# A change to a kernel

A Trainium2 kernel in raw Bass for eight cores. Each change is traced through the code before it is run; then its result is given, and at the end why.

## The inputs

From the reference program:

~~~python
kernel_name = 'mk_recurrent_d1_jaxref_1024_29ab9c'
~~~

The reference program's inputs, by name, type and shape, before any split over the cores:

~~~text
L0_attn_x: float32 [8, 2048, 1024]
L0_attn_win_f: float32 [4096, 1024]
L0_attn_wconv_f: float32 [2048, 1, 4]
L0_attn_bconv_f: float32 [2048]
L0_attn_wx_f: float32 [96, 2048]
L0_attn_wdt_f: float32 [2048, 64]
L0_attn_bdt_f: float32 [2048]
L0_attn_Alog_f: float32 [2048, 16]
L0_attn_Dp_f: float32 [2048]
L0_attn_wout_f: float32 [1024, 2048]
L0_attn_win_b: float32 [4096, 1024]
L0_attn_wconv_b: float32 [2048, 1, 4]
L0_attn_bconv_b: float32 [2048]
L0_attn_wx_b: float32 [96, 2048]
L0_attn_wdt_b: float32 [2048, 64]
L0_attn_bdt_b: float32 [2048]
L0_attn_Alog_b: float32 [2048, 16]
L0_attn_Dp_b: float32 [2048]
L0_attn_wout_b: float32 [1024, 2048]
L0_attn_wproj: float32 [1024, 2048]
L0_attn_bproj: float32 [1024]
L0_ffn_W1: float32 [4096, 1024]
L0_ffn_b1: float32 [4096]
L0_ffn_W2: float32 [1024, 4096]
L0_ffn_b2: float32 [1024]
~~~

## The kernel

This version passes the check below. Parts that the changes do not touch are left out, as marked.

~~~python
import math
from collections import defaultdict
from contextlib import ExitStack
import numpy as np
import concourse.bass as bass
import concourse.mybir as mybir
from concourse.bass_utils import run_bass_kernel_spmd
F32 = mybir.dt.float32
BF16 = mybir.dt.bfloat16
AF = mybir.ActivationFunctionType
ALU = mybir.AluOpType
AX = mybir.AxisListType.X
P = 128
T, D, E, NS, RK, FF = 2048, 1024, 2048, 16, 64, 4096
TC = 512
NCH = T // TC
NET = E // P
NKD = D // P
NFT = FF // P
GN = 4
NG = NS // GN
NSTEP = 2 * NCH * NET
# ... lines 23 to 27 left out
NQ = 56
FARAWAY = 1e36
YB, MU, MC, MB = 4, 5, 6, 7
def info(s):
    j, et = divmod(s, NET)
# ... lines 33 to 40 left out
def carried(s):
    return s < NSTEP and info(s)[0] % NCH != 0
def carry_out(s):
    return info(s)[0] % NCH != NCH - 1
def fix_no(s):
# ... lines 46 to 51 stand in the diff
    return MC if s <= NSTEP - LEAD + 2 else MU
WSEQ = [("u", a) for a in range(NET)] + [("z", 0)]
for _s in range(NSTEP):
    WSEQ += [("u", a) for a in u_tiles(_s)]
    if _s + 1 < NSTEP:
        WSEQ.append(("z", _s + 1))
# ... lines 58 to 64 left out
    j, et, fwd, c, half = info(idx)
# ... lines 66 to 91 left out
        self.out_no = {}
        self.G = -1
# ... lines 94 to 328 left out
def build_program():
# ... lines 330 to 334 left out
    for s_ in "fb":
# ... lines 336 to 341 left out
        din(f"alog_{s_}", (P, NET * NS))
# ... lines 343 to 348 left out
    def scr(name, shape):
        return nc.dram_tensor(name, list(shape), BF16, kind="Internal").ap()
    winq = scr("winq", (2, 2 * NET, P, D))
    diagq = scr("diagq", (2 * NET, P, 640))
    bc_scr = scr("bc_scr", (4, NS * TC))
    y_scr = scr("y_scr", (2 * NET, P, T))
    wp_scr = scr("wp_scr", (NKD, P, 2 * NET, P))
# ... lines 356 to 362 stand in the diff
            return ctx.enter_context(nc.sbuf_tensor(name, [rows, cols], dt))
        def sem(name):
            return ctx.enter_context(nc.semaphore(name))
        def sems(name, k):
# ... lines 367 to 375 stand in the diff
            c_done, gated, capped, total_done, product_done = (
                sem(n) for n in ("consts_set", "stats_done", "normed", "diag_done", "a_done",
                                 "cb2_done", "du_done", "diagB0_done", "scanned", "c_done", "gated",
                                 "capped", "total_done", "product_done"))
        far_set, b_done, pc_done, acar_done, carry_added, zeroed = (
            sem(n) for n in ("far_set", "b_done", "pc_done", "acar_done", "carry_added",
                             "zeroed"))
        ld_const, ld_alog, ld_id, ld_wx, ld_wdt = (
            sem(n) for n in ("ld_const", "ld_alog", "ld_id", "ld_wx", "ld_wdt"))
        ld_x = sems("ld_x", 10)
        st_diag = sems("st_diag", 12)
        ld_w0 = sems("ld_w0_", NET)
        ld_win, ld_winc, st_win = sems("ld_win", 3), sems("ld_winc", 3), sems("st_win", 3)
        st_cast = sems("st_cast", 8)
        ld_slab, ld_slabc = sems("ld_slab", 2), sems("ld_slabc", 2)
# ... lines 391 to 397 stand in the diff
        st_ev = sems("st_ev", 2)
        ld_gx, st_out = sems("ld_gx", 3), sems("st_out", 3)
        ld_half = st_diag[0:4]
        xn = sb("xn", NKD * T)
        Bsl = sb("Bsl", 5 * GN * TC)
        Csl = sb("Csl", 5 * GN * TC)
# ... lines 404 to 411 left out
        duT = sb("duT", 2 * TC)
        hb = sb("hb", 4 * GN * TC)
        hcar = sb("hcar", NET * NS, F32)
        acx = sb("acx", 2 * NS, F32)
        acar = sb("acar", 2 * NS)
# ... lines 417 to 427 left out
        ident = sb("ident", P)
# ... lines 429 to 437 left out
        ps = ctx.enter_context(nc.psum_tensor("ps", [P, 8 * TC], F32))
# ... lines 439 to 444 left out
        bT = gacc[:, 0:4 * NS]
        def bank(i):
            return ps[:, i * TC:(i + 1) * TC]
        def ring(t, n, k):
            return t[:, (n % k) * TC:(n % k + 1) * TC]
# ... lines 450 to 459 left out
        def win_sl(i):
            if i < 10:
                return Bsl[:, i * D:(i + 1) * D]
            if i < NET:
                return Csl[:, (i - 10) * D:(i - 9) * D]
# ... lines 465 to 468 left out
        def hb_sl(G):
            return hb[:, (G % 4) * 2048:(G % 4 + 1) * 2048]
        def hb_half(G, p_):
            return hb_sl(G)[:, p_ * 1024:(p_ + 1) * 1024]
        def ring5(t, q):
            return t[:, (q % 5) * 2048:(q % 5 + 1) * 2048]
        def diagB_sl(j, g):
# ... lines 476 to 486 stand in the diff
            return acar[:, s % 2 * NS:s % 2 * NS + NS]
# ... lines 488 to 496 left out
        def out_x(n):
            if n < 3 * NKD:
                return ring(xo, n, 3)
# ... lines 500 to 502 left out
            return xn[:, dm * T + 3 * TC:dm * T + 4 * TC]
# ... lines 504 to 515 stand in the diff
            uses[bk] += 1
            turn[what] = (bk, uses[bk])
# ... lines 518 to 523 left out
            bk, k = turn[what]
            e.wait_ge(free[bk], k)
# ... lines 526 to 536 stand in the diff
            w, m = divmod(i, 64)
            return 96 * w + (m + 1 if m < 32 else 32 + 2 * (m - 31))
        def tensor_program(pe):
            def project(kind, idx, bk):
# ... lines 541 to 549 left out
                for k in range(NKD):
                    mm = pe.matmul(out=bank(bk), lhsT=win_sl(i)[:, k * P:(k + 1) * P],
                                   rhs=xn_sl(k, c), start=(k == 0), stop=(k == NKD - 1))
                mm.then_inc(full[bk], 1)
            def turn_x(i, bk):
                pe.wait_ge(normed, i + 1)
                take(pe, bk, ("turn", i))
                pb = bank(bk).bitcast(BF16)
                for k in range(NKD):
                    tr = pe.transpose(out=pb[:, k * P:(k + 1) * P],
                                      in_=xnt(i)[:, k * P:(k + 1) * P], identity=ident[:])
                tr.then_inc(full[bk], 1)
            def convolve(a, bk):
# ... lines 563 to 572 left out
                for sft in range(4):
# ... lines 574 to 578 left out
                    mm = pe.matmul(out=o, lhsT=dg, rhs=i, start=(sft == 0),
                                   stop=(sft == 3 and not halo))
                    if halo and sft > 0:
# ... lines 582 to 586 left out
                        mm = pe.matmul(out=o, lhsT=dg, rhs=i, start=False, stop=(sft == 3))
                mm.then_inc(full[bk], 1)
            def dt_b_c(j, bk):
# ... lines 590 to 593 left out
                for et in range(NET):
                    mm = pe.matmul(out=bank(bk)[0:96, :], lhsT=wx[:, et * 96:(et + 1) * 96],
                                   rhs=ring(uring, j * NET + et, UR), start=(et == 0),
                                   stop=(et == NET - 1))
                mm.then_inc(full[bk], 1)
            def delta_in(s):
# ... lines 600 to 605 left out
                pe.matmul(out=bank(bk), lhsT=wdt[:, et * P:(et + 1) * P],
                          rhs=ring(dbc, j, 2)[0:RK, :], start=True, stop=True).then_inc(full[bk], 1)
            def times_b(G):
                s, g = divmod(G, NG)
                if s >= NSTEP:
                    return
                j, et = divmod(s, NET)
                cr = carried(s)
                if g == 0:
                    taken_out(pe, "duT", s)
                if et == 0:
                    if j == 0:
                        pe.wait_ge(diagB0_done, g + 1)
                    else:
                        pe.wait_ge(ld_D[g % 2], d_turn(j, g))
                if G >= 1:
                    pe.wait_ge(scanned, 2 * G - 1)
                else:
                    pe.wait_ge(free[0], uses[0])
                    pe.wait_ge(free[1], uses[1])
                if cr and g == 0:
                    pe.wait_ge(acar_done, fix_no(s) + 1)
                for k in range(4):
                    for n in range(2):
                        i = 2 * k + n
                        mm = pe.matmul(out=ps[:, n * TC + k * P:n * TC + (k + 1) * P],
                                       lhsT=ring(duT, s, 2)[:, k * P:(k + 1) * P],
                                       rhs=diagB_sl(j, g)[:, i * P:(i + 1) * P],
                                       start=(k == 0), stop=(k == 3 and not cr))
                if cr:
                    for n in range(2):
                        t0 = n * TC + first(s)
                        a0 = GN * g + n
# ... lines 639 to 644 stand in the diff
                pb = bank(MU).bitcast(BF16)
                for k in range(4):
                    tr = pe.transpose(out=pb[:, k * P:(k + 1) * P],
                                      in_=ring(du, s, 2)[:, k * P:(k + 1) * P], identity=ident[:])
                if j is not None:
                    taken_out(pe, "dbc", j)
                    for k in range(4):
                        tr = pe.transpose(out=pb[:, TC + k * 96:TC + (k + 1) * 96],
                                          in_=ring(dbc, j, 2)[0:96, k * P:(k + 1) * P],
                                          identity=ident[0:96, 0:96])
                tr.then_inc(full[MU], 1)
            def sum_states(G):
                s, g = divmod(G, NG)
                if g == 0:
                    pe.wait_ge(ld_dd[s % 2], 16 * (s // 2 + 1))
                    if s >= 1:
# ... lines 661 to 668 stand in the diff
                mm.then_inc(y_summed, 1)
            def units(s, g):
                for what, *v in plan.units[s, g]:
                    if what == "wp":
# ... lines 673 to 677 left out
                        for k in range(NKD):
                            o = k * TC + (et % 4) * P
                            q = h_ * 8192 + k * D + hf * TC
                            mm = pe.matmul(out=bank(MB), lhsT=slab_sl(i)[:, o:o + P],
                                           rhs=big[:, q:q + TC], start=(k == 0),
                                           stop=(k == NKD - 1))
                        mm.then_inc(full[MB], 1)
                    elif what == "ffn1":
# ... lines 686 to 689 left out
                        for k in range(NKD):
                            o = k * TC + (ft % 4) * P
                            mm = pe.matmul(out=bank(MB), lhsT=slab_sl(i)[:, o:o + P],
                                           rhs=xn_sl(k, c), start=(k == 0), stop=(k == NKD - 1))
                        mm.then_inc(full[MB], 1)
                    elif what == "ffn2":
# ... lines 696 to 701 left out
                        for ft in range(8 * part, 8 * part + 8):
                            mm = pe.matmul(out=bank(MB), lhsT=slab_sl(i)[:, ft * P:(ft + 1) * P],
                                           rhs=ring(big, ft, NFT), start=(ft == 0),
                                           stop=(ft == NFT - 1))
                        if part == 3:
                            mm.then_inc(full[MB], 1)
                    elif what == "out":
# ... lines 709 to 716 left out
                        for k in range(8 * part, 8 * part + 8):
                            mm = pe.matmul(out=bank(bk), lhsT=slab_sl(i)[:, k * P:(k + 1) * P],
                                           rhs=ring(big, k, 32), start=(k == 0), stop=(k == 31))
                        if part == 3:
                            mm.then_inc(full[bk], 1)
# ... lines 722 to 724 left out
                    elif what == "half":
# ... lines 726 to 730 left out
                        for k in range(8 * part, 8 * part + 8):
                            mm = pe.matmul(out=bank(MB), lhsT=half_sl(dm)[:, k * P:(k + 1) * P],
                                           rhs=ring(big, k, 32), start=(k == 0),
                                           stop=(k == NET - 1))
                        if part == 1:
                            mm.then_inc(full[MB], 1)
# ... lines 737 to 765 left out
            times_b(0)
            delta_in(1)
            for s in range(NSTEP):
# ... lines 769 to 777 left out
                times_b(G0 + 1)
                units(s, 0)
                if s >= 1:
                    sum_states(G0 - 1)
                if s + 2 < NSTEP:
# ... lines 783 to 788 stand in the diff
                for a, bk in zip(us, (MU, MB)):
                    project("u", a, bk)
# ... lines 791 to 795 left out
                times_b(G0 + 3)
# ... lines 797 to 804 left out
                times_b(G0 + 4)
# ... lines 806 to 809 left out
            for dm in range(NKD):
# ... lines 811 to 815 left out
                if dm == 2:
                    pe.wait_ge(scanned, 2 * NSTEP * NG)
                take(pe, bk, ("last", dm))
                for k in range(NET):
# ... lines 820 to 824 left out
                    mm = pe.matmul(out=bank(bk), lhsT=half_sl(m)[:, k * P:(k + 1) * P], rhs=r,
                                   start=(k == 0), stop=(k == NET - 1))
                mm.then_inc(full[bk], 1)
# ... lines 828 to 832 left out
        def scalar_program(act):
            def rstd(c):
                act.wait_ge(stats_done, 8 * c + 8 + c)
                r = lnst[:, 96 + 4 * c:100 + 4 * c]
                act.activation(out=r, in_=mv[:, 8 * c + 1:8 * c + 8:2], func=AF.Ln,
                               bias=cst[:, 0:1]).then_inc(rstd_done, 1)
                act.wait_ge(rstd_done, 2 * c + 1)
                act.activation(out=r, in_=r, func=AF.Exp, scale=-0.5).then_inc(rstd_done, 1)
            def put_x(i):
                bk = turn["turn", i][0]
                complete(act, "turn", i)
                act.activation(out=xn[:].rearrange("p (k t) -> p k t", k=NKD)
                               [:, :, i * P:(i + 1) * P],
                               in_=bank(bk).bitcast(BF16).rearrange("p (k t) -> p k t", k=NKD),
                               func=AF.Copy).then_inc(free[bk], 1)
            def put_u(a):
# ... lines 849 to 853 left out
                op = act.activation(out=ring(uraw, a, 2), in_=bank(bk), func=AF.Copy)
                if j % NCH != NCH - 1:
                    src = bank(bk)[:, TC - 3:TC] if fwd else bank(bk)[:, 0:3]
                    op = act.activation(out=tail_sl(j, et), in_=src, func=AF.Copy)
                op.then_inc(free[bk], 1)
            def silu_u(a):
# ... lines 860 to 862 left out
                if a >= UR:
                    act.wait_ge(dskipped, a - UR + 1)
                    act.wait_ge(du_done, a - UR + 1)
                act.activation(out=ring(uring, a, UR), in_=bank(bk), func=AF.Silu,
                               bias=cb[:, half * 32 + et:half * 32 + et + 1]).then_inc(free[bk], 1)
            def silu_z(s):
# ... lines 869 to 872 left out
                act.activation(out=ring(zb, s, 2), in_=bank(bk), func=AF.Silu) \
                    .then_inc(free[bk], 1)
            def put_dbc(j):
                bk = turn["dbc", j][0]
                complete(act, "dbc", j)
                if j >= 1:
                    complete(act, "delta", j * NET - 1 - NET if j > 1 else 0)
# ... lines 880 to 893 stand in the diff
                                   in_=pb[:, TC:TC + 4 * 96].rearrange("p (k n) -> p k n", k=4)
                                   [:, :, RK:RK + NS], func=AF.Copy).then_inc(bT_done, 1)
                act.activation(out=ring(duT, s, 2), in_=pb[:, 0:TC], func=AF.Copy).then_inc(free[MU], 1)
            def delta_exp(s):
# ... lines 898 to 900 left out
                if s >= 1:
                    act.wait_ge(delta_done, s)
                if 2 <= s < NQ + 2:
                    act.activation(out=spe[:], in_=bank(bk), func=AF.Exp,
# ... lines 905 to 909 left out
                act.activation(out=bank(bk), in_=bank(bk), func=AF.Relu, scale=-1.0,
                               bias=cb2[:, half * NET + et:half * NET + et + 1]) \
                    .then_inc(relu_done, 1)
                act.wait_ge(relu_done, s + 1 if s < 2 else s - NQ + 1)
                act.activation(out=spe[:], in_=bank(bk), func=AF.Exp, scale=-1.0,
                               bias=cst[:, 3:4]).then_inc(free[bk], 1)
            def delta_ln(s):
                if 2 <= s < NQ + 2:
                    act.wait_ge(capped, s - 1)
# ... lines 919 to 922 left out
                if carried(s):
                    t0 = first(s)
                    act.activation(out=dt0[:, s % 3:s % 3 + 1], in_=spe[:, t0:t0 + 1],
                                   func=AF.Ln, bias=1.0).then_inc(dt0_done, 1)
                act.activation(out=ring(delta, s, 3), in_=spe[:], func=AF.Ln, bias=1.0) \
                    .then_inc(delta_done, 1)
            def carry_factor(s):
                j, et, fwd, c, half = info(s)
                k = fix_no(s)
                act.wait_ge(dt0_done, k + 1)
                if k >= 2:
                    act.wait_ge(acar_done, k - 1)
                act.activation(out=acx_sl(s), in_=A_sb[:, half * 256 + et * NS:
                                                       half * 256 + (et + 1) * NS],
                               func=AF.Exp, scale=dt0[:, s % 3:s % 3 + 1]).then_inc(acx_done, 1)
            def decay(G, p_):
                s, g = divmod(G, NG)
                if s >= NSTEP:
                    return
                j, et, fwd, c, half = info(s)
# ... lines 943 to 965 stand in the diff
                    complete(act, *unit)
                    if what in ("wp", "ffn2"):
# ... lines 968 to 970 left out
                    if what == "wp":
                        op = act.activation(out=ring(ev, n, 2), in_=bank(MB), func=AF.Copy)
                    elif what == "ffn1":
                        c, ft = v
                        op = act.activation(out=ring(big, ft, NFT), in_=bank(MB), func=AF.Relu,
                                            bias=bcols[:, ft:ft + 1])
                    elif what == "ffn2":
                        c, dm = v
                        op = act.activation(out=ring(ev, n, 2), in_=bank(MB), func=AF.Silu,
                                            bias=bcols[:, NFT + dm:NFT + dm + 1])
                    else:
                        dm = v[0]
                        op = act.activation(out=part_sl(dm), in_=bank(MB), func=AF.Identity,
                                            bias=bcols[:, NFT + NKD + dm:NFT + NKD + dm + 1])
                    op.then_inc(free[MB], 1)
            def sweep(s, slot):
                for what, *v in plan.sweep[s, slot]:
                    if what == "abs":
# ... lines 989 to 991 left out
                        act.activation(out=q_sl(i), in_=q_sl(i), func=AF.Abs,
                                       accum_out=gacc[:, 32 * w + m:32 * w + m + 1]) \
                            .then_inc(swept, 1)
                    elif what == "scale":
# ... lines 996 to 1000 left out
                        act.activation(out=q_sl(i), in_=q_sl(i), func=AF.Identity,
                                       scale=gacc[:, 68 + w:69 + w], bias=cst[:, 1:2]) \
                            .then_inc(swept, 1)
                    elif what == "sign":
                        m = v[0]
                        i = m // 32 * 64 + 32 + m % 32
                        act.wait_ge(swept, swept_by(i) - 1)
                        if m >= 2:
                            act.wait_ge(st_q[m % 2], 16 * (m // 2))
                        act.activation(out=qout[:, (i % 2) * D:(i % 2 + 1) * D], in_=q_sl(i),
                                       func=AF.Sign, bias=cst[:, 2:3]).then_inc(swept, 1)
# ... lines 1012 to 1025 left out
            act.activation(out=A_sb[:], in_=A_sb[:], func=AF.Exp).then_inc(a_exp, 1)
# ... lines 1027 to 1044 left out
            decay(0, 0)
            decay(1, 0)
# ... lines 1047 to 1049 left out
            for s in range(NSTEP):
# ... lines 1051 to 1055 left out
                decay(G0, 1)
# ... lines 1057 to 1064 left out
                if s in (1, 2):
                    rstd(s + 1)
                    for i in range(4 * s + 4, 4 * s + 8):
# ... lines 1068 to 1079 stand in the diff
                decay(G0 + 2, 1)
                evac(s, "1b")
# ... lines 1082 to 1085 left out
                if s + 2 < NSTEP:
                    delta_ln(s + 2)
                    if carried(s + 2):
                        carry_factor(s + 2)
                sweep(s, "2")
                decay(G0 + 4, 0)
                keep_carry(G0 + 2)
                decay(G0 + 3, 1)
                evac(s, "2")
                if jd is not None and jd < 2 * NCH - 1:
# ... lines 1096 to 1101 stand in the diff
                for i in range(4 * c, 4 * c + 4):
                    dve.wait_ge(ld_x[i % 10], 16 * (i // 10 + 1))
# ... lines 1104 to 1113 left out
                dve.wait_ge(rstd_done, 2 * c + 2)
# ... lines 1115 to 1125 left out
            def diag(i):
# ... lines 1127 to 1130 left out
                dve.tensor_mul(out=diag_sl(i).rearrange("p (k t) -> p k t", k=5),
                               in0=ident[:].unsqueeze(1).broadcast_to([P, 5, P]),
                               in1=cw[:, i * 5:(i + 1) * 5].unsqueeze(2)
                               .broadcast_to([P, 5, P])).then_inc(diag_done, 1)
            def diag_b0(g):
                complete(dve, "u", 2 * g + 1)
                dve.tensor_mul(
                    out=diagB_sl(0, g).rearrange("p (k n t) -> p k n t", k=4, n=2),
                    in0=ident[:].unsqueeze(1).unsqueeze(1).broadcast_to([P, 4, 2, P]),
                    in1=bT.rearrange("p (k n) -> p k n", k=4)[:, :, GN * g:GN * g + 2]
                    .unsqueeze(3).broadcast_to([P, 4, 2, P])).then_inc(diagB0_done, 1)
            def delta_u(s):
                dve.wait_ge(delta_done, s + 1)
                taken_out(dve, "conv", s)
                dve.tensor_mul(out=ring(du, s, 2), in0=ring(delta, s, 3), in1=ring(uring, s, UR)) \
                    .then_inc(du_done, 1)
            def scan(G, p_):
                s, g = divmod(G, NG)
                h = hb_half(G, p_)
                a = ps[:, p_ * 1024:(p_ + 1) * 1024]
# ... lines 1151 to 1171 stand in the diff
                if s % NET == 0:
                    dve.wait_ge(ld_C[q % 5], 16 * (q // 5 + 1))
                dve.tensor_mul(out=hb_half(G, 1), in0=hb_half(G, 1),
                               in1=ring5(Csl, q)[:, 1024:2048]).then_inc(c_done, 1)
            def gate(s):
                dve.wait_ge(y_summed, NG * s + NG)
# ... lines 1178 to 1180 left out
                dve.tensor_mul(out=ring(yb, s, 2), in0=bank(YB), in1=ring(zb, s, 2)) \
                    .then_inc(gated, 1)
            def cap(s):
                taken_out(dve, "delta", s)
                dve.tensor_scalar(out=spe[:], in0=spe[:], scalar1=math.exp(SPCAP), scalar2=None,
                                  op0=ALU.min).then_inc(capped, 1)
            def out_add(n, bk):
# ... lines 1188 to 1192 left out
                dve.tensor_add(out=out_x(n), in0=bank(bk).bitcast(BF16)[:, 0:TC], in1=out_x(n)) \
                    .then_inc(free[bk], 1)
            def units(s, g):
                for what, *v in plan.units[s, g]:
                    if what == "tail":
# ... lines 1198 to 1202 left out
                        dve.scalar_tensor_tensor(
                            out=ring(pst, n, 3), in0=bank(bk),
                            scalar=bcols[:, NFT + NKD + dm:NFT + NKD + dm + 1],
                            in1=ring(gst, n, 3), op0=ALU.add, op1=ALU.mult).then_inc(free[bk], 1)
# ... lines 1207 to 1209 left out
            def total(s, slot):
                for what, *v in plan.sweep[s, slot]:
                    if what == "total":
                        w = v[0]
                        dve.wait_ge(swept, swept_by(64 * w + 31))
# ... lines 1215 to 1235 left out
            dve.wait_ge(a_exp, 1)
# ... lines 1237 to 1256 left out
            dve.wait_ge(bT_done, 1)
# ... lines 1258 to 1296 left out
            for dm in range(NKD):
# ... lines 1298 to 1305 left out
                dve.tensor_mul(out=ring(pst, n, 3), in0=part_sl(dm), in1=last_g(dm)) \
# ... lines 1307 to 1310 left out
        def gpsimd_program(pool):
# ... lines 1312 to 1334 left out
            def far(s):
                t0 = first(s)
                pool.wait_ge(du_done, s + 1)
# ... lines 1338 to 1344 stand in the diff
                if g == 0:
                    pool.wait_ge(du_done, s + 1)
                if s % NET == 0:
                    pool.wait_ge(ld_B[q % 5], 16 * (q // 5 + 1))
                if G >= 4:
                    pool.wait_ge(y_summed, G - 3)
                pool.tensor_mul(out=hb_half(G, 1).rearrange("p (n t) -> p n t", n=2),
                                in0=ring(du, s, 2).unsqueeze(1).broadcast_to([P, 2, TC]),
                                in1=bcast_sl(j, g).rearrange("p (n t) -> p n t", n=2)) \
                    .then_inc(b_done, 1)
                if carried(s):
                    t0 = 2 * TC + first(s)
                    o = hb_sl(G)[:, t0:t0 + TC + 1:TC]
# ... lines 1358 to 1364 stand in the diff
                s, g = divmod(G, NG)
# ... lines 1366 to 1378 stand in the diff
                pool.tensor_mul(out=acar_sl(s), in0=acx_sl(s),
                                in1=hcar[:, et * NS:(et + 1) * NS]).then_inc(acar_done, 1)
# ... lines 1381 to 1383 left out
            pool.dma_start(out=ident[:], in_=dr["identity"]).then_inc(ld_id, 16)
            cast_slab(0)
            cast_slab(1)
            pool.memset(ring5(Csl, 4), 0.0).then_inc(zeroed, 1)
# ... lines 1388 to 1396 left out
            times_b(0)
            times_b(1)
            for s in range(NSTEP):
# ... lines 1400 to 1409 left out
                times_c(G0 - 1)
                times_b(G0 + 2)
                drip(G0 + 1)
                if more:
                    far(s + 1)
# ... lines 1415 to 1427 stand in the diff
                    complete(pool, "dbc", NCH - 1)
                    pool.dma_start(out=wx[:].rearrange("p (k m) -> p k m", k=NET),
# ... lines 1430 to 1433 left out
            times_c(NSTEP * NG - 1)
        def sync_program(sp):
# ... lines 1436 to 1461 left out
            def load_diagc(a):
                if NET <= a < NSTEP:
# ... lines 1464 to 1467 left out
                    sp.dma_start(out=ring(diagc, a, 2), in_=diagq[i][:, 0:512]) \
                        .then_inc(ld_dc[a % 2], 16)
            def load_diagd(s):
                if s < NSTEP:
# ... lines 1472 to 1474 left out
                    if s >= 2:
                        sp.wait_ge(dskipped, s - 1)
                    sp.dma_start(out=diagd[:, (s % 2) * P:(s % 2 + 1) * P],
                                 in_=diagq[i][:, 512:640]).then_inc(ld_dd[s % 2], 16)
# ... lines 1479 to 1485 stand in the diff
                                        g * 2048 + 1024:(g + 1) * 2048]
                             .unsqueeze(1).broadcast_to([1, P, 1024])).then_inc(ld_B[q % 5], 16)
            def load_d(j, g):
                q = j * NG + g
                if q >= 5:
                    sp.wait_ge(b_product,
                               (j if g else j - 1) * NET * NG - NG + (g - 1) % NG + 1)
# ... lines 1493 to 1507 stand in the diff
                             .unsqueeze(1).broadcast_to([1, P, 2048])).then_inc(ld_C[q % 5], 16)
            def spread_bc(j):
                o = (j % 2) * TC
                taken_out(sp, "dbc", j)
                if j >= 2:
                    for q in range((j - 2) * NG, (j - 1) * NG):
                        sp.wait_ge(ld_B[q % 5], 16 * (q // 5 + 1))
                        sp.wait_ge(ld_C[q % 5], 16 * (q // 5 + 1))
                sp.dma_start(out=bc_scr[2 * (j % 2):2 * (j % 2) + 1, :],
                             in_=dbc[RK:RK + NS, o:o + TC]).then_inc(st_bc[j % 2], 16)
                sp.dma_start(out=bc_scr[2 * (j % 2) + 1:2 * (j % 2) + 2, :],
                             in_=dbc[RK + NS:RK + 2 * NS, o:o + TC]).then_inc(st_bc[j % 2], 16)
                load_c(j, 0)
# ... lines 1521 to 1532 stand in the diff
                sp.dma_start(out=y_scr[half * NET + et][:, c * TC:(c + 1) * TC],
                             in_=ring(yb, s, 2)).then_inc(st_y[s % 2], 16)
# ... lines 1535 to 1546 left out
            def load_half(m):
# ... lines 1548 to 1550 left out
                elif m < 12:
# ... lines 1552 to 1589 left out
            def evac(s, slot):
                for unit in plan.evac[s, slot]:
# ... lines 1592 to 1601 left out
                    else:
                        _, c, dm = unit
                        sp.dma_start(out=g_scr[c, dm], in_=ring(ev, n, 2)).then_inc(st_ev[n % 2], 16)
            def units(s, g):
                for what, *v in plan.units[s, g]:
                    if what == "load":
# ... lines 1608 to 1612 left out
                        sp.dma_start(out=ring(gst, n, 3), in_=g_scr[c, dm]).then_inc(ld_gx[n % 3], 16)
# ... lines 1614 to 1629 left out
            def sweep(s, slot):
                for what, *v in plan.sweep[s, slot]:
                    if what == "load":
# ... lines 1633 to 1644 left out
                        if Q_PREV[i] is not None:
                            sp.wait_ge(swept, swept_by(Q_PREV[i]))
                        sp.dma_start(out=dst, in_=src).then_inc(ld_q[q_place(i)], 16)
                    elif what == "sign":
# ... lines 1649 to 1652 left out
                        sp.wait_ge(swept, swept_by(i))
# ... lines 1654 to 1679 left out
            for g in range(NG):
                load_b(0, g)
# ... lines 1682 to 1689 left out
            for s in range(NSTEP):
                G0 = s * NG
                j = s // NET
                us = u_tiles(s)
                jd = coming(s, 13)
# ... lines 1695 to 1701 stand in the diff
                group(G0)
                evac(s, "silu")
                evac(s, "0")
                if last_et:
                    load_b(j + 1, 2)
                    load_d(j + 1, 1)
                    store_dg(j + 1, 3, 0)
# ... lines 1709 to 1711 left out
                if soon:
                    load_b(j + 1, 0)
# ... lines 1714 to 1721 stand in the diff
                sweep(s, "1")
                units(s, 1)
                if last_et:
                    store_dg(j + 1, 3, 1)
# ... lines 1726 to 1730 left out
                    load_slab("u", a)
                if jd == 2 * NCH - 1:
                    spread_bc(jd)
                if soon:
                    store_dg(j + 1, 1, 1)
                group(G0 + 2)
# ... lines 1737 to 1742 stand in the diff
                sweep(s, "2")
                if soon:
                    store_dg(j + 1, 2, 0)
                if s + 1 < NSTEP:
                    load_slab("z", s + 1)
                group(G0 + 3)
                if jd is not None and jd < 2 * NCH - 1:
# ... lines 1750 to 1754 left out
                sweep(s, "3b")
                if jd is not None:
# ... lines 1757 to 1762 stand in the diff
                    load_c(j + 1, 3)
                sweep(s, "fill")
# ... lines 1765 to 1831 left out
~~~

## The check

Each version is built for the chip and then run in the instruction-level simulator with its race detector on. The run must end, and the outputs must be finite and agree with the reference within bounds. A version can fail by a data race, a semaphore race, a deadlock, NaN or inf, wrong values, a read of memory that it has not written, or a refusal by the build. The simulator fills memory that was never written with NaN and refuses most reads of bytes that still belong to an earlier tile.

## Change 1, to the kernel above

~~~diff
--- before.py
+++ after.py
@@ -46,6 +46,24 @@
     return s - NET if s < NCH * NET else s - 2 * NET
 def out_no(s):
     return s if s < (NCH - 1) * NET else s - NET
+PE_GROUPS = (1,)
+PE_CHUNKS = range(1, 6)
+def whole(G):
+    s, g = divmod(G, NG)
+    return 0 <= s < NSTEP and g in PE_GROUPS and s // NET in PE_CHUNKS
+WHOLE_TO = [0]
+SPLIT_CARRY_TO = [0]
+KEPT_EARLY_TO = [0]
+for _G in range(NSTEP * NG):
+    WHOLE_TO.append(WHOLE_TO[-1] + whole(_G))
+    KEPT_EARLY_TO.append(KEPT_EARLY_TO[-1] + (carry_out(_G // NG) and whole(_G)))
+    SPLIT_CARRY_TO.append(SPLIT_CARRY_TO[-1] + (carried(_G // NG) and not whole(_G)))
+def whole_no(G):
+    return WHOLE_TO[G + 1]
+def split_no(G):
+    return G + 1 - WHOLE_TO[G + 1]
+def pc_no(G):
+    return G + 1 + WHOLE_TO[G + 1]
 def first(s):
     return 0 if info(s)[2] else TC - 1
 def delta_bank(s):
@@ -356,7 +374,7 @@
     w1q = scr("w1q", (NKD, P, NKD, TC))
     w2q = scr("w2q", (NKD, P, NFT, P))
     g_scr = scr("g_scr", (NCH, NKD, P, TC))
-    dg_scr = scr("dg_scr", (NG, P * 1025))
+    dg_scr = scr("dg_scr", (NG + len(PE_GROUPS), P * 1025))
     plan = Plan()
     with ExitStack() as ctx:
         def sb(name, cols, dt=BF16, rows=P):
@@ -367,9 +385,10 @@
             return [sem(f"{name}{i}") for i in range(k)]
         full, free = (
             [sem(f"{n}{i}") if i != YB else None for i in range(8)] for n in ("full", "free"))
-        dskipped, y_summed, b_product = (sem(n) for n in ("dskipped", "y_summed", "b_product"))
-        exp_hb, exp_ps, delta_done, dt0_done, acx_done, carry_a, bT_done, swept, rstd_done, \
-            a_exp = (sem(n) for n in ("exp_hb", "exp_ps", "delta_done", "dt0_done", "acx_done",
+        dskipped, y_summed, b_product, b_second = (
+            sem(n) for n in ("dskipped", "y_summed", "b_product", "b_second"))
+        exp_0, exp_1, delta_done, dt0_done, acx_done, carry_a, bT_done, swept, rstd_done, \
+            a_exp = (sem(n) for n in ("exp_0", "exp_1", "delta_done", "dt0_done", "acx_done",
                                       "carry_a", "bT_done", "swept", "rstd_done", "a_exp"))
         relu_done = sem("relu_done")
         consts_set, stats_done, normed, diag_done, a_done, cb2_done, du_done, diagB0_done, scanned, \
@@ -391,7 +410,7 @@
         ld_big, ld_bigc = sems("ld_big", 2), sems("ld_bigc", 2)
         ld_dc, ld_dd = sems("ld_dc", 2), sems("ld_dd", 2)
         st_bc = sems("st_bc", 2)
-        st_zero, st_dg = sem("st_zero"), sems("st_dg", NG)
+        st_zero, st_dg = sem("st_zero"), sems("st_dg", NG + len(PE_GROUPS))
         ld_B, ld_D, ld_C = sems("ld_B", 5), sems("ld_D", 2), sems("ld_C", 5)
         st_y = sems("st_y", 2)
         ld_q, st_q = sems("ld_q", 3), sems("st_q", 2)
@@ -476,11 +495,13 @@
             return ring5(Bsl, j * NG + g)[:, 0:1024]
         def bcast_sl(j, g):
             return ring5(Bsl, j * NG + g)[:, 1024:2048]
-        def dg_tile(g):
-            return dg_scr[g, 0:P * 1024].rearrange("(p c) -> p c", p=P)
+        def dg_no(g, p_):
+            return NG + PE_GROUPS.index(g) if p_ else g
+        def dg_tile(g, p_):
+            return dg_scr[dg_no(g, p_), 0:P * 1024].rearrange("(p c) -> p c", p=P)
         def dg_diag(g, n):
-            return dg_scr[g].rearrange("(t c) -> t c", c=1025)[:, 0:1024] \
-                .rearrange("t (k m c) -> m k t c", k=4, m=2)[n, :, :, 0]
+            return dg_scr[dg_no(g, n // 2)].rearrange("(t c) -> t c", c=1025)[:, 0:1024] \
+                .rearrange("t (k m c) -> m k t c", k=4, m=2)[n % 2, :, :, 0]
         def acx_sl(s):
             return acx[:, s % 2 * NS:s % 2 * NS + NS]
         def acar_sl(s):
@@ -504,12 +525,13 @@
         def x_view(c, dm):
             return dr["x"][c * TC:(c + 1) * TC, dm * P:(dm + 1) * P] \
                 .rearrange("(q p) f -> p q f", p=P)
-        def h_last(G):
+        def h_last(G, n0, n1):
             o = TC - 1 if info(G // NG)[2] else 0
-            return hb_sl(G)[:, o:o + (GN - 1) * TC + 1:TC]
-        def h_keep(G):
+            return hb_sl(G)[:, o + n0 * TC:o + (n1 - 1) * TC + 1:TC]
+        def h_keep(G, n0, n1):
             s, g = divmod(G, NG)
-            return hcar[:, s % NET * NS + g * GN:s % NET * NS + (g + 1) * GN]
+            o = s % NET * NS + g * GN
+            return hcar[:, o + n0:o + n1]
         turn = {}
         uses = [0] * 8
         def take(pe, bk, what):
@@ -526,11 +548,10 @@
         def d_turn(j, g):
             return 16 * (2 * (j - 1) + g // 2 + 1)
         def carry_no(G):
-            s, g = divmod(G, NG)
-            return NG * fix_no(s) + g + 1
+            return SPLIT_CARRY_TO[G + 1]
         def keep_no(G):
             s, g = divmod(G, NG)
-            return NG * out_no(s) + g + 1
+            return NG * out_no(s) + g + 1 + KEPT_EARLY_TO[G + 1]
         def x_turn(k):
             return 16 * len(range(k, 16, 10))
         def swept_by(i):
@@ -639,6 +660,30 @@
                         mm = pe.matmul(out=ps[:, t0:t0 + 1], lhsT=ident[:],
                                        rhs=acar_sl(s)[:, a0:a0 + 1], start=False, stop=True)
                 mm.then_inc(b_product, 1)
+            def times_b_second(G):
+                if not whole(G):
+                    return
+                s, g = divmod(G, NG)
+                j, et = divmod(s, NET)
+                q = j * NG + g
+                cr = carried(s)
+                if et == 0:
+                    pe.wait_ge(ld_B[q % 5], 16 * (q // 5 + 1))
+                pe.wait_ge(scanned, 2 * G)
+                for k in range(4):
+                    for n in range(2):
+                        i = 2 * k + n
+                        mm = pe.matmul(out=ps[:, (2 + n) * TC + k * P:(2 + n) * TC + (k + 1) * P],
+                                       lhsT=ring(duT, s, 2)[:, k * P:(k + 1) * P],
+                                       rhs=bcast_sl(j, g)[:, i * P:(i + 1) * P],
+                                       start=(k == 0), stop=(k == 3 and not cr))
+                if cr:
+                    for n in range(2):
+                        t0 = (2 + n) * TC + first(s)
+                        a0 = GN * g + 2 + n
+                        mm = pe.matmul(out=ps[:, t0:t0 + 1], lhsT=ident[:],
+                                       rhs=acar_sl(s)[:, a0:a0 + 1], start=False, stop=True)
+                mm.then_inc(b_second, 1)
             def turn_du(s, j):
                 pe.wait_ge(du_done, s + 1)
                 take(pe, MU, ("duT", s))
@@ -661,8 +706,8 @@
                         pe.wait_ge(gated, s)
                     pe.matmul(out=bank(YB), lhsT=diagd[:, (s % 2) * P:(s % 2 + 1) * P],
                               rhs=ring(uring, s, UR), start=True, stop=False).then_inc(dskipped, 1)
-                pe.wait_ge(pc_done, G + 1)
-                pe.wait_ge(c_done, G + 1)
+                pe.wait_ge(pc_done, pc_no(G))
+                pe.wait_ge(c_done, split_no(G))
                 for n in range(GN):
                     mm = pe.matmul(out=bank(YB), lhsT=ident[:], rhs=ring(hb_sl(G), n, GN),
                                    start=False, stop=(g == NG - 1 and n == GN - 1))
@@ -783,6 +828,7 @@
                     delta_in(s + 2)
                 if more:
                     turn_du(s + 1, None)
+                times_b_second(G0 + 1)
                 times_b(G0 + 2)
                 total(s, "1")
                 units(s, 1)
@@ -880,14 +926,16 @@
                 if j >= 2:
                     act.wait_ge(st_bc[j % 2], 32 * (j // 2))
                 if j >= 3:
-                    for g in range(NG):
-                        act.wait_ge(st_dg[g], 32 * (j - 2))
+                    for d_ in range(len(st_dg)):
+                        act.wait_ge(st_dg[d_], 32 * (j - 2))
                 act.activation(out=ring(dbc, j, 2)[0:96, :], in_=bank(bk)[0:96, :],
                                func=AF.Copy).then_inc(free[bk], 1)
             def put_du(s, j):
                 complete(act, "duT", s)
                 if s >= 2:
                     act.wait_ge(b_product, NG * (s - 1))
+                    if whole_no(NG * (s - 1) - 1):
+                        act.wait_ge(b_second, whole_no(NG * (s - 1) - 1))
                 pb = bank(MU).bitcast(BF16)
                 if j is not None:
                     act.activation(out=bT.rearrange("p (k n) -> p k n", k=4),
@@ -943,23 +991,33 @@
                 if g == 0 and p_ == 0:
                     act.wait_ge(delta_done, s + 1)
                     act.wait_ge(far_set, s + 1)
-                if p_ == 0 and G >= 4:
+                in_hb = p_ == 0 or whole(G)
+                if in_hb and G >= 4:
                     act.wait_ge(y_summed, G - 3)
-                if p_ == 1 and G >= 1:
+                elif in_hb:
+                    pass
+                elif p_ == 1 and G >= 1:
                     act.wait_ge(scanned, 2 * G)
                 elif p_ == 1:
                     act.wait_ge(free[2], uses[2])
                     act.wait_ge(free[3], uses[3])
                 for n in (2 * p_, 2 * p_ + 1):
                     col = half * 256 + et * NS + g * GN + n
-                    act.activation(out=bank(n) if p_ else ring(hb_sl(G), n, GN),
+                    act.activation(out=ring(hb_sl(G), n, GN) if in_hb else bank(n),
                                    in_=ring(delta, s, 3), func=AF.Exp,
                                    scale=A_sb[:, col:col + 1]) \
-                        .then_inc(exp_ps if p_ else exp_hb, 1)
+                        .then_inc(exp_1 if p_ else exp_0, 1)
             def keep_carry(G):
                 if G >= 0 and carry_out(G // NG):
+                    n0 = 2 if whole(G) else 0
                     act.wait_ge(scanned, 2 * G + 2)
-                    act.activation(out=h_keep(G), in_=h_last(G), func=AF.Copy).then_inc(carry_a, 1)
+                    act.activation(out=h_keep(G, n0, GN), in_=h_last(G, n0, GN), func=AF.Copy) \
+                        .then_inc(carry_a, 1)
+            def keep_first(G):
+                if whole(G) and carry_out(G // NG):
+                    act.wait_ge(scanned, 2 * G + 1)
+                    act.activation(out=h_keep(G, 0, 2), in_=h_last(G, 0, 2), func=AF.Copy) \
+                        .then_inc(carry_a, 1)
             def evac(s, slot):
                 for unit in plan.evac[s, slot]:
                     what, *v = unit
@@ -1068,12 +1126,14 @@
                         put_x(i)
                 decay(G0 + 2, 0)
                 keep_carry(G0)
-                decay(G0 + 1, 1)
+                if not whole(G0 + 1):
+                    decay(G0 + 1, 1)
                 evac(s, "1")
                 if s + 2 < NSTEP:
                     delta_exp(s + 2)
                 if more:
                     put_du(s + 1, None)
+                keep_first(G0 + 1)
                 sweep(s, "1")
                 decay(G0 + 3, 0)
                 keep_carry(G0 + 1)
@@ -1096,6 +1156,8 @@
                     put_dbc(jd)
                 sweep(s, "3")
                 decay(G0 + 5, 0)
+                if whole(G0 + 5):
+                    decay(G0 + 5, 1)
                 sweep(s, "3b")
         def vector_program(dve):
             def stats(c):
@@ -1151,21 +1213,27 @@
                 if not info(s)[2]:
                     h, a = h[:, ::-1], a[:, ::-1]
                 if p_ == 0:
-                    dve.wait_ge(exp_hb, 2 * G + 2)
+                    dve.wait_ge(exp_0, 2 * G + 2)
                     dve.wait_ge(b_product, G + 1)
                     d0, d1 = h, a
                 else:
-                    dve.wait_ge(exp_ps, 2 * G + 2)
-                    if carried(s):
-                        dve.wait_ge(carry_added, carry_no(G))
+                    dve.wait_ge(exp_1, 2 * G + 2)
+                    if whole(G):
+                        dve.wait_ge(b_second, whole_no(G))
+                        d0, d1 = h, a
                     else:
-                        dve.wait_ge(b_done, G + 1)
-                    d0, d1 = a, h
+                        if carried(s):
+                            dve.wait_ge(carry_added, carry_no(G))
+                        else:
+                            dve.wait_ge(b_done, split_no(G))
+                        d0, d1 = a, h
                 dve.tensor_tensor_scan(out=h, data0=d0, data1=d1, initial=0.0, op0=ALU.mult,
                                        op1=ALU.add).then_inc(scanned, 1)
             def times_c(G):
                 s, g = divmod(G, NG)
                 q = s // NET * NG + g
+                if whole(G):
+                    return
                 if carry_out(s):
                     dve.wait_ge(carry_a, keep_no(G))
                 dve.wait_ge(scanned, 2 * G + 2)
@@ -1338,7 +1406,7 @@
                 pool.memset(ring(delta, s, 3)[:, t0:t0 + 1], FARAWAY).then_inc(far_set, 1)
             def times_b(G):
                 s, g = divmod(G, NG)
-                if s >= NSTEP:
+                if s >= NSTEP or whole(G):
                     return
                 j = s // NET
                 q = j * NG + g
@@ -1358,7 +1426,7 @@
                     a0 = GN * g + 2
                     if g == 0:
                         pool.wait_ge(acar_done, fix_no(s) + 1)
-                    pool.wait_ge(b_done, G + 1)
+                    pool.wait_ge(b_done, split_no(G))
                     pool.tensor_add(out=o, in0=o, in1=acar_sl(s)[:, a0:a0 + 2]) \
                         .then_inc(carry_added, 1)
             def times_c(G):
@@ -1366,13 +1434,25 @@
                 q = s // NET * NG + g
                 if G < 0:
                     return
-                pool.wait_ge(c_done, G + 1)
+                pool.wait_ge(c_done, split_no(G))
+                if whole(G):
+                    pool.wait_ge(scanned, 2 * G + 1)
                 if carry_out(s):
-                    pool.wait_ge(carry_a, keep_no(G))
+                    pool.wait_ge(carry_a, keep_no(G) - whole(G))
                 if s % NET == 0:
                     pool.wait_ge(ld_C[q % 5], 16 * (q // 5 + 1))
                 pool.tensor_mul(out=hb_half(G, 0), in0=hb_half(G, 0),
                                 in1=ring5(Csl, q)[:, 0:1024]).then_inc(pc_done, 1)
+            def times_c_second(G):
+                s, g = divmod(G, NG)
+                q = s // NET * NG + g
+                if s < NQ:
+                    pool.wait_ge(capped, s + 1)
+                pool.wait_ge(scanned, 2 * G + 2)
+                if carry_out(s):
+                    pool.wait_ge(carry_a, keep_no(G))
+                pool.tensor_mul(out=hb_half(G, 1), in0=hb_half(G, 1),
+                                in1=ring5(Csl, q)[:, 1024:2048]).then_inc(pc_done, 1)
             def carry_in(s):
                 et = s % NET
                 pool.wait_ge(acx_done, fix_no(s) + 1)
@@ -1415,13 +1495,22 @@
                     if carried(s + 1):
                         carry_in(s + 1)
                 times_c(G0)
-                times_b(G0 + 3)
+                if whole(G0 + 1):
+                    times_c(G0 + 1)
+                else:
+                    times_b(G0 + 3)
                 casts(s, "1")
                 drip(G0 + 2)
-                times_c(G0 + 1)
-                times_b(G0 + 4)
+                if whole(G0 + 1):
+                    times_c_second(G0 + 1)
+                    times_b(G0 + 3)
+                else:
+                    times_c(G0 + 1)
+                    times_b(G0 + 4)
                 drip(G0 + 3)
                 times_c(G0 + 2)
+                if whole(G0 + 1):
+                    times_b(G0 + 4)
                 times_b(G0 + 5)
                 casts(s, "3")
                 if s == NCH * NET - LEAD:
@@ -1479,7 +1568,15 @@
             def load_b(j, g):
                 q = j * NG + g
                 if q >= 5:
-                    sp.wait_ge(b_done, (j if g else j - 1) * NET * NG - NG + (g - 1) % NG + 1)
+                    G = (j if g else j - 1) * NET * NG - NG + (g - 1) % NG
+                    if whole(G):
+                        sp.wait_ge(b_second, whole_no(G))
+                    else:
+                        sp.wait_ge(b_done, split_no(G))
+                if whole(j * NET * NG + g):
+                    sp.wait_ge(st_dg[dg_no(g, 1)], 32 * j)
+                    sp.dma_start(out=bcast_sl(j, g), in_=dg_tile(g, 1)).then_inc(ld_B[q % 5], 16)
+                    return
                 sp.wait_ge(st_bc[j % 2], 32 * (j // 2 + 1))
                 sp.dma_start(out=bcast_sl(j, g),
                              in_=bc_scr[2 * (j % 2):2 * (j % 2) + 1,
@@ -1493,15 +1590,15 @@
                 sp.wait_ge(st_dg[g], 32 * j)
                 if d_turn(j, g) > 16:
                     sp.wait_ge(ld_D[g % 2], d_turn(j, g) - 16)
-                sp.dma_start(out=diagB_sl(j, g), in_=dg_tile(g)).then_inc(ld_D[g % 2], 16)
+                sp.dma_start(out=diagB_sl(j, g), in_=dg_tile(g, 0)).then_inc(ld_D[g % 2], 16)
             def load_c(j, g):
                 q = j * NG + g
                 if q == 4:
-                    sp.wait_ge(st_zero, 16 * NG)
+                    sp.wait_ge(st_zero, 16 * len(st_dg))
                 if q >= 5:
                     G = (j if g else j - 1) * NET * NG - NG + (g - 1) % NG
-                    sp.wait_ge(c_done, G + 1)
-                    sp.wait_ge(pc_done, G + 1)
+                    sp.wait_ge(c_done, split_no(G))
+                    sp.wait_ge(pc_done, pc_no(G))
                 sp.wait_ge(st_bc[j % 2], 32 * (j // 2 + 1))
                 sp.dma_start(out=ring5(Csl, q),
                              in_=bc_scr[2 * (j % 2) + 1:2 * (j % 2) + 2, g * 2048:(g + 1) * 2048]
@@ -1521,12 +1618,15 @@
             def store_dg(j, g, n):
                 o = (j % 2) * TC
                 if j == 1:
-                    sp.wait_ge(st_zero, 16 * NG)
+                    sp.wait_ge(st_zero, 16 * len(st_dg))
+                elif n < 2:
+                    sp.wait_ge(ld_D[g % 2], d_turn(j - 1, g))
                 else:
-                    sp.wait_ge(ld_D[g % 2], d_turn(j - 1, g))
+                    q = (j - 1) * NG + g
+                    sp.wait_ge(ld_B[q % 5], 16 * (q // 5 + 1))
                 n0 = RK + GN * g + n
                 sp.dma_start(out=dg_diag(g, n), in_=dbc[n0:n0 + 1, o:o + TC],
-                             allow_slow_non_contiguous=True).then_inc(st_dg[g], 16)
+                             allow_slow_non_contiguous=True).then_inc(st_dg[dg_no(g, n // 2)], 16)
             def store_y(s):
                 j, et, fwd, c, half = info(s)
                 sp.wait_ge(gated, s + 1)
@@ -1695,7 +1795,10 @@
                 soon = coming(s, 14) is not None
                 last_et = s % NET == NET - 1 and j + 1 < 2 * NCH
                 if last_et:
-                    load_b(j + 1, 1)
+                    if whole(G0 + NG + 1):
+                        store_dg(j + 1, 1, 3)
+                    else:
+                        load_b(j + 1, 1)
                     load_d(j + 1, 0)
                 if soon:
                     store_dg(j + 1, 0, 1)
@@ -1714,8 +1817,8 @@
                     store_dg(j + 1, 1, 0)
                 if s == 3:
                     sp.wait_ge(zeroed, 1)
-                    for g in range(NG):
-                        sp.dma_start(out=dg_tile(g), in_=ring5(Csl, 4)[:, 0:1024]) \
+                    for g, p_ in [(g, 0) for g in range(NG)] + [(g, 1) for g in PE_GROUPS]:
+                        sp.dma_start(out=dg_tile(g, p_), in_=ring5(Csl, 4)[:, 0:1024]) \
                             .then_inc(st_zero, 16)
                 group(G0 + 1)
                 evac(s, "1")
@@ -1737,6 +1840,8 @@
                 units(s, 2)
                 load_diagd(s + 2)
                 if last_et:
+                    if whole(G0 + NG + 1):
+                        load_b(j + 1, 1)
                     load_b(j + 1, 3)
                     load_c(j + 1, 1)
                 evac(s, "2")
@@ -1757,6 +1862,8 @@
                     store_dg(jd, 0, 0)
                 if soon:
                     store_dg(j + 1, 2, 1)
+                    if whole(G0 + 2 * NG + 1):
+                        store_dg(j + 1, 1, 2)
                 if last_et:
                     load_d(j + 1, 3)
                     load_c(j + 1, 2)
~~~

### Trace

1. The diff, in order.
 - Helpers: `whole` is true for g=1 with j in 1..5; prefix tables give `whole_no`, `split_no`, `pc_no`, and new `carry_no`, `keep_no`.
 - `dg_scr` and `st_dg` grow from 4 to 5; `dg_no`, `dg_tile`, `dg_diag` gain a second half.
 - Semaphores: `b_second` added; `exp_hb`, `exp_ps` become `exp_0`, `exp_1`.
 - `h_last`, `h_keep` take a range of states.
 - PE: `times_b_second` writes PSUM banks 2 and 3; `sum_states` waits on new counts.
 - ACT: `put_dbc`, `put_du` waits; `decay` puts half 1 of a whole group in hb; `keep_first`; calls moved in the loop.
 - DVE: `scan` operands and waits; `times_c` skips whole groups.
 - Pool: `times_b` skips whole groups; `times_c` altered; `times_c_second`; reordered calls.
 - SP: `load_b`, `load_c`, `store_dg`, the zeroing of dg tiles, and call positions.

2. Counts. For G=65 (s=16, j=1): `whole_no`=1, `split_no`=65, `pc_no`=67. Pool issues `pc_done` once for each of G=0..64 and twice for 65, so 67 follows `times_c_second(65)`. `c_done` has 65 increments through G=64, and 65 is skipped, so `split_no(66)`=66 names the split group 66. These agree.

3. carry_a. In a step the order is `keep_carry(G0)`, `keep_first(G0+1)`, `keep_carry(G0+1)`. For G=65, `out_no(16)`=16, so `keep_no`=64+1+1+1=67. Earlier increments are 64 for steps 0..15 and one for G=64, so the early one makes 66 and the late one 67. Pool's `keep_no(G) - whole(G)` is 66 and `times_c_second` waits for 67. The counts close.

4. Does `times_b_second` overwrite banks still in use? `pe.wait_ge(scanned, 2 * G)` for G=65 is 130, that is scan(64,1) finished, the last reader of banks 2 and 3. The next writer, `decay(66,1)`, waits for `scanned` 132, after scan(65,1). `first_mm` clears the bits of a bank, as the Trainium skill's PSUM page says, and the diag matmuls start each bank once with `start=(k == 0)`, four blocks k; the second block at k=1 meets clear bits on its own columns and overwrites. Operand acar_sl is covered by the earlier wait on `acar_done` in `times_b` at g=0 of the same queue.

5. duT reuse: `put_du` at s waits `b_second` at `whole_no(NG*(s-1)-1)`, the last group of step s-2, and the ring is two deep. That closes.

6. DRAM tiles. `store_dg(j,1,2)` comes at et 14 and `(j,1,3)` at et 15, then `load_b(j+1,1)` waits `st_dg[4]` at 32*j. For j=1 that is 32: two stores. For j=5 it is 160. `put_dbc(7)` waits 32*5=160, all that `st_dg[4]` ever gets, so no hang. The zeroing loop sends 5 DMAs and the waits read `16 * len(st_dg)`=80. Reuse of the tile waits on `ld_B` of the previous j. Closed.

7. Bsl slot: `load_b(j,2)` frees against G with g=1, whole, and takes `b_second`; for g other than 2 the split branch takes `b_done`. For j=6, g=2, G lies in j=5 and is still whole. Closed.

8. hb for a whole half: `decay(G,1)` takes `in_hb` and waits `y_summed` G-3, so sum_states(G-4), the last reader of that slot, is finished. The slot data therefore are safe to write early.

9. exp_1 order. The ACT calls of half 1 near step 15 to 16: in step 15 (G0=60) come `decay(60,1)`, `decay(61,1)`, `decay(62,1)`, `decay(63,1)`, and at its end `decay(G0 + 5, 0)` then, as whole(65) is true, `decay(G0 + 5, 1)`, which is G=65. Only in step 16 comes `decay(G0, 1)`, G=64. So group 65 precedes group 64 on the ACT queue.
 Before the end of step 15, groups 0..63 gave 128 increments of `exp_1`. `decay(65,1)` makes 130, `decay(64,1)` makes 132.

10. Which wait guards scan(64,1)? `dve.wait_ge(exp_1, 2 * G + 2)` is 130. Does 130 still mean that the factors of group 64 are in banks 2 and 3? No: 130 is reached by `decay(65,1)`, which wrote hb, not the banks. G=64 is split (g=0), so the scan reads `d0 = a`, the banks that `decay(64,1)` writes. The increments are all on one in-order engine, so the value 130 has one well-defined cause; it is simply the wrong instruction.

11. Does another wait order the two? scan(64,1) also waits `carry_added` (j=1 is carried), which comes from Pool after `b_done` and `acar_done`; `acar_done` comes from Pool's `carry_in`, which waits for `carry_factor` in step 14, before `decay(64,1)`. scan(64,0) waits `exp_0` 130 and `b_product` 65, neither behind `decay(64,1)`. `decay(64,1)` itself waits `scanned` 128, met by scan(63,1), the same event after which DVE may go on to scan(64,0) and scan(64,1). The printed ACT operation that follows and that needs group 64, `keep_carry(64)`, waits `scanned` 130 and so cannot come before the scan. DVE's loop body and lines 1057 to 1064 of ACT are left out; a DVE wait there on an ACT operation just after `decay(64,1)` is not shown.

12. Consequence. ACT writes banks 2 and 3 while DVE may read them, with no order between the two. The Trainium skill's PSUM page names ScalarE and VectorE on one bank and quadrant together as a collision. In practice scan(64,0) takes some time, so the write may well land first, but nothing obliges it. The same repeats at every step of j=1..5, for each g=0 group ahead of a whole one. For scan(65,1) the wait is 132, which covers both decays, so only g=0 is exposed.

13. Pool order for hang: `times_c(65)` precedes `times_b(67)`; it needs scan(65,0) and `keep_first(65)`, neither behind `times_b(67)`. `times_c_second(65)` needs `capped` 17, that is cap(18), whose `delta_exp(18)` stands before `keep_first` on ACT. No cycle appears in the printed lines.

14. Weighing. The counts of carry, product and load semaphores hold. The one fault is that half 1 of the whole group was moved ahead of half 1 of the group before it while the scan still counts `exp_1` in group order. A race detector should report the unordered write of bank 2 or 3 by `decay` against the read in `scan` first, around step 16; wrong values would depend on timing. The forecast is a data race on PSUM.

Verdict before the run: it fails with a data race (chance of passing: 8 in 100).

### Result

The version failed with a data race.

~~~text
PsumBankConflict: PSUM bank conflict (core 0): DVE READ(ps) and the earlier Activation WRITE(ps) both use PSUM bank 2, partitions 0-31, and nothing orders them: the earlier instruction is Activation instruction #630 and engine DVE is only synchronized with Activation instructions through #629.
Prior Instruction I-20830 : ACT Activation out=[dt.float32@ps_set+1024:[[4096, 128], [1, 512]]] in=[dt.bfloat16@delta_set+512:[[1536, 128], [1, 512]], 0, dt.float32@A_sb_set+2:[[512, 128], [1, 1]], 0] func=ActivationFunctionType.Exp  update:S[exp_1]++1
Current Instruction I-28950 : DVE TensorScalarPtr out=[dt.bfloat16@hb_set+1024:[[8192, 128], [1, 1024]]] in=[dt.float32@ps_set+1024:[[4096, 128], [1, 1024]], 0, dt.bfloat16@hb_set+1024:[[8192, 128], [1, 1024]]] op0=AluOpType.mult reverse0=False op1=AluOpType.add reverse1=False apply_transpose=False is_tensor_scalar_addr=False is_scalar_tensor_tensor=True is_tensor_tensor_scan=True negate_second_output=False  update:S[scanned]++1
~~~

## Trying a fix

Steps 9 to 12 found this. `A_sb_set+2` with `delta_set+512` is `decay(64, 1)`, n=2, instruction #630; the DVE instruction is `scan(64, 1)`, whose wait for 130 ends with `decay(65, 1)`. For the group before a whole one the wait has to count both pairs, 132; the early `decay` call can stay.

~~~diff
--- before.py
+++ after.py
@@ -1218,5 +1218,5 @@
                     d0, d1 = h, a
                 else:
-                    dve.wait_ge(exp_1, 2 * G + 2)
+                    dve.wait_ge(exp_1, 2 * G + 2 + 2 * whole(G + 1))
                     if whole(G):
                         dve.wait_ge(b_second, whole_no(G))
~~~

`scan(64, 1)` now waits for 132, reached only after `decay(65, 1)` and `decay(64, 1)`; `scan(65, 1)` still waits for 132. The longer count adds no cycle: both calls precede that point on the ACT queue, and `decay(66, 1)`, which needs the scan, is not counted. The other printed counts of carries and products follow their queue order. What remains is a second fault hidden behind the first, most likely in the moved loads or in left-out lines. Chance of passing: 83 in 100.

The patched version passed the check.

The run confirms that waiting for 132 orders `scan(64, 1)` behind `decay(64, 1)`, and no second fault showed; the patched version was not run on a chip. The patch cures the fault. It keeps the early `decay` call and adds no order beyond what the ACT queue requires, since group 65's pair comes before group 64's there. The same line mends every g=0 group ahead of a whole one, so no other place needs mending.

## Why change 1 failed

The rule comes from the code: a wait for a count covers an instruction only if the count cannot be reached without that instruction's increment or one ordered behind its completion. Before the change, `decay` for half 1 was issued in group order, so `2 * G + 2` could be reached only by group G's own pair.

A chip is exposed too: the Trainium skill's PSUM page says ScalarE and VectorE together on one bank and quadrant raise `PSUM_COLLISION` and may return wrong data; stale factors are also possible. Not run on a chip.

The trace in hindsight. The forecast was right, by the right cause. Steps 9 and 10 decided it. The message settles step 11's doubt about the left-out DVE loop body and ACT lines: no wait there orders the pair.

Step 7 is false in "`load_b(j,2)` frees against G with g=1, whole": for j=1, G is 64-4+1 = 61, in j=0, and for j=7 it is 445, in j=6. Both are split and take `b_done`; the sentence holds for j=2 to 6. The code handles both branches, so the slot still closes.

Step 6 slips an index in "`load_b(j+1,1)` waits `st_dg[4]` at 32*j": the wait uses the call's own j, so `load_b(j,1)` waits 32*j, as its figures 32 and 160 assume; the conclusion stands. Its "comes at et 14" rests on `coming`, which is left out.

To carry over. When a change moves a call ahead of another on one engine and both increment the same semaphore, recount which instruction delivers each waited value. Here that meant raising the wait of the group before a whole one by the two increments that now come first.
